# A change to a kernel

A Trainium2 kernel in raw Bass for eight cores. Each change is traced through the code before it is run; then its result is given, and at the end why.

## The inputs

From the reference program:

~~~python
kernel_name = 'mk_seq_preln_d1_jaxref_1024_4ea94b'
def setup_inputs(seed: int = 0):
    np.random.seed(seed)
    _w = jnp.asarray
    def _L0_attn_setup():
        import jax, jax.numpy as jnp
        import numpy as np
        B, T, D = (2, 2048, 1024)
        H = 16
        HD = D // H
        DL = 512
        NR = 64
        EPS = 1.1920929e-07
        def _rms_norm(x, w):
            ms = jnp.mean(jnp.square(x), axis=-1, keepdims=True)
            return x * jax.lax.rsqrt(ms + EPS) * w
        key = jax.random.key(seed)
        ks = jax.random.split(key, 10)
        s = 0.02
        return {'x': jax.random.normal(ks[0], (B, T, D), dtype=jnp.float32), 'W_DQ': jax.random.normal(ks[1], (DL, HD), dtype=jnp.float32) * s, 'W_UQ': jax.random.normal(ks[2], (HD, DL), dtype=jnp.float32) * s, 'W_DKV': jax.random.normal(ks[3], (2 * DL, HD), dtype=jnp.float32) * s, 'W_UKV': jax.random.normal(ks[4], (2 * HD, 2 * DL), dtype=jnp.float32) * s, 'W_QR': jax.random.normal(ks[5], (NR, HD), dtype=jnp.float32) * s, 'W_KR': jax.random.normal(ks[6], (NR, HD), dtype=jnp.float32) * s, 'W_O': jax.random.normal(ks[7], (HD, HD), dtype=jnp.float32) * s, 'q_norm_w': jnp.ones((HD,), dtype=jnp.float32), 'k_norm_w': jnp.ones((HD,), dtype=jnp.float32)}
    _L0_attn_in = _L0_attn_setup()
    def _L0_ffn_setup():
        import jax, jax.numpy as jnp
        import numpy as np
        N_EMBD = 1024
        N_STATE = 4096
        key = jax.random.key(seed)
        k_x, k_w1, k_b1, k_w2, k_b2 = jax.random.split(key, 5)
        x = jax.random.normal(k_x, (4, 2048, N_EMBD), dtype=jnp.float32)
        w1 = jax.random.normal(k_w1, (N_EMBD, N_STATE), dtype=jnp.float32) * (1.0 / np.sqrt(N_EMBD))
        b1 = jax.random.normal(k_b1, (N_STATE,), dtype=jnp.float32) * 0.02
        w2 = jax.random.normal(k_w2, (N_STATE, N_EMBD), dtype=jnp.float32) * (1.0 / np.sqrt(N_STATE))
        b2 = jax.random.normal(k_b2, (N_EMBD,), dtype=jnp.float32) * 0.02
        return {'x': x, 'w1': w1, 'b1': b1, 'w2': w2, 'b2': b2}
    _L0_ffn_in = _L0_ffn_setup()
    _d = {
        "L0_attn_x": _L0_attn_in["x"],
        "L0_attn_W_DQ": _L0_attn_in["W_DQ"],
        "L0_attn_W_UQ": _L0_attn_in["W_UQ"],
        "L0_attn_W_DKV": _L0_attn_in["W_DKV"],
        "L0_attn_W_UKV": _L0_attn_in["W_UKV"],
        "L0_attn_W_QR": _L0_attn_in["W_QR"],
        "L0_attn_W_KR": _L0_attn_in["W_KR"],
        "L0_attn_W_O": _L0_attn_in["W_O"],
        "L0_attn_q_norm_w": _L0_attn_in["q_norm_w"],
        "L0_attn_k_norm_w": _L0_attn_in["k_norm_w"],
        "L0_ffn_w1": _L0_ffn_in["w1"],
        "L0_ffn_b1": _L0_ffn_in["b1"],
        "L0_ffn_w2": _L0_ffn_in["w2"],
        "L0_ffn_b2": _L0_ffn_in["b2"],
    }
    _x0 = _d["L0_attn_x"]
    _d["L0_attn_x"] = jax.random.normal(jax.random.fold_in(jax.random.key(seed), 1), (32, 2048, 1024), dtype=_x0.dtype)
    del _x0
    return _d
~~~

## The kernel

This version passes the check below. Parts that the changes do not touch are left out, as marked.

~~~python
import numpy as np
import concourse.bass as bass
import concourse.mybir as mybir
from concourse.bass_utils import run_bass_kernel_spmd
from contextlib import ExitStack
F32 = mybir.dt.float32
BF16 = mybir.dt.bfloat16
AF = mybir.ActivationFunctionType
ALU = mybir.AluOpType
AX = mybir.AxisListType
B, T, D = 4, 2048, 1024
FF = 4096
H = 16
HD = 64
DL = 512
NFC = D // 128
NHC = FF // 128
NB = T // 512
NW = B * NB
NT = NW * 4
NPAIR = H // 2
# ... lines 22 to 76 stand in the diff
                    evict = None
                    continue
                yield "second", first - 1, q
                q += 1
# ... lines 81 to 102 stand in the diff
    for kind, a, k in schedule():
        if kind == "context" and k == 4 * qb_of(a) + 3:
            done.append(a)
        if kind == "slot":
            ends[a] = done
            done = []
    return ends
# ... lines 110 to 128 stand in the diff
    wdq_d = nc.dram_tensor("WDQ", [DL, HD], F32, kind="ExternalInput").ap()
    wuq_d = nc.dram_tensor("WUQ", [HD, DL], F32, kind="ExternalInput").ap()
    wdkv_d = nc.dram_tensor("WDKV", [2 * DL, HD], F32, kind="ExternalInput").ap()
# ... lines 132 to 137 left out
    w1_d = nc.dram_tensor("W1", [D, FF], F32, kind="ExternalInput").ap()
    b1_d = nc.dram_tensor("B1", [FF], F32, kind="ExternalInput").ap()
    w2_d = nc.dram_tensor("W2", [FF, D], F32, kind="ExternalInput").ap()
    b2_d = nc.dram_tensor("B2", [D], F32, kind="ExternalInput").ap()
    y_out = nc.dram_tensor("y", [B, T, D], F32, kind="ExternalOutput").ap()
    x2s = nc.dram_tensor("x2s", [B * T, D], F32, kind="Internal").ap()
    k_s = nc.dram_tensor("k_s", [B, NPAIR, 128, T], BF16, kind="Internal").ap()
    v_s = nc.dram_tensor("v_s", [B, NPAIR, 128, 16, 128], BF16, kind="Internal").ap()
    w1_s = nc.dram_tensor("w1_s", [8, 128, NFC, 512], BF16, kind="Internal").ap()
    w2_s = nc.dram_tensor("w2_s", [8, 128, 16, 256], BF16, kind="Internal").ap()
    es = ExitStack()
    with es:
# ... lines 150 to 164 left out
        b1col = sb("b1col", [128, NHC])
        bias_w = sb("bias_w", [128, 128], BF16)
        b2r = sb("b2r", [128, D], BF16)
        ps_s = ps("ps_s", [128, 1024])
        ps_t = ps("ps_t", [128, 1024])
# ... lines 170 to 172 left out
        def sem(name):
            return nc.alloc_semaphore(name)
        def sems(name, k):
            return [nc.alloc_semaphore(f"{name}{i}") for i in range(k)]
        d_w = sem("d_w")
        po_chain = sem("po_chain")
# ... lines 179 to 192 stand in the diff
        ac_lnv2 = sem("ac_lnv2")
        ac_rstd2 = sem("ac_rstd2")
        po_x2h = sem("po_x2h")
        d_x2t = sems("d_x2t", 2)
        dv_ms = sem("dv_ms")
        ac_lnr = sem("ac_lnr")
        ac_rs = sem("ac_rs")
        po_xk = sem("po_xk")
        d_xq = sems("d_xq", 2)
        d_xk = sems("d_xk", 2)
        d_vs = sems("d_vs", 2)
        ac_vt = sem("ac_vt")
        ac_k3 = sem("ac_k3")
        d_ks = sems("d_ks", 2)
        d_kl = sems("d_kl", 3)
        d_vl = sems("d_vl", 2)
        pe_s = sem("pe_s")
        dv_s = sem("dv_s")
        dv_m8 = sem("dv_m8")
        dv_hi = sem("dv_hi")
# ... lines 213 to 218 stand in the diff
        ac_rl = sem("ac_rl")
        dv_cx = sem("dv_cx")
        d_cx = sems("d_cx", 2)
        d_xp = sems("d_xp", 3)
# ... lines 223 to 228 stand in the diff
        dv_y = sem("dv_y")
        d_xr = sems("d_xr", 4)
        d_o = sems("d_o", 4)
        with ExitStack() as su:
# ... lines 233 to 250 left out
            b1_raw = tb("b1_raw", [NHC, 128])
            b2_raw = tb("b2_raw", [128, D])
            b2_hi = tb("b2_hi", [128, D], BF16)
# ... lines 254 to 256 left out
            wv_t = tb("wv_t", [HD, HD])
            t1_t = tb("t1_t", [HD, HD])
        hT = sb("hT", [128, NHC * 512], BF16)
# ... lines 260 to 266 stand in the diff
            rstd = [asb(f"rstd{i}", [128, 1], F32) for i in range(2)]
            xl2 = [asb(f"xl2{i}", [128, D], F32) for i in range(2)]
            x2h = [asb(f"x2h{i}", [128, D]) for i in range(2)]
            bst2 = [asb(f"bst2{i}", [128, 12], F32) for i in range(2)]
            mv2 = [asb(f"mv2{i}", [128, 2], F32) for i in range(2)]
            lnv2 = [asb(f"lnv2{i}", [128, 1], F32) for i in range(2)]
            rstd2 = [asb(f"rstd2{i}", [128, 1], F32) for i in range(2)]
            x2T = asb("x2T", [128, NFC * 512])
            wst = [asb(f"wst{i}", [128, 4096]) for i in range(RING)]
            xr = [asb(f"xr{i}", [128, D], F32) for i in range(4)]
            k_sb = [asb(f"k_sb{i}", [128, T]) for i in range(3)]
            v_sb = [asb(f"v_sb{i}", [128, T]) for i in range(2)]
            p_t = [asb(f"p_t{i}", [128, 1024]) for i in range(4)]
            qT = [asb(f"qT{i}", [128, NFC * 512]) for i in range(2)]
            xT = asb("xT", [128, NFC * 512])
            xkT = asb("xkT", [128, NFC * 512])
            xln = [asb(f"xln{i}", [128, D], F32) for i in range(2)]
            xq = asb("xq", [128, D])
            xk = asb("xk", [128, D])
# ... lines 286 to 294 stand in the diff
            cxT = [asb(f"cxT{i}", [128, 512]) for i in range(2)]
            mcol = [asb(f"mcol{i}", [128, 32], F32) for i in range(2)]
            m8 = asb("m8", [128, 8], F32)
            mst = [asb(f"mst{i}", [128, 512]) for i in range(2)]
            mrow = [asb(f"mrow{i}", [128, 512]) for i in range(2)]
# ... lines 300 to 305 stand in the diff
            g.memset(tri_q[:], 0.0).then_inc(po_chain, 1)
            g.memset(tri_k[:], 0.0).then_inc(po_chain, 1)
            g.memset(aux_w[:], 0.0).then_inc(po_chain, 1)
            g.wait_ge(po_chain, 4)
            g.affine_select(out=id_f[:], in_=id_f[:], compare_op=ALU.not_equal,
                            fill=1.0, base=0, pattern=[[-1, 128]],
                            channel_multiplier=1).then_inc(po_set, 1)
            g.affine_select(out=tri_q[:], in_=tri_q[:], compare_op=ALU.is_ge,
                            fill=NEG_BIG, base=0, pattern=[[-1, 128]],
                            channel_multiplier=1).then_inc(po_set, 1)
            g.affine_select(out=tri_k[:], in_=tri_k[:], compare_op=ALU.is_ge,
                            fill=NEG_BIG, base=0, pattern=[[1, 128]],
# ... lines 318 to 340 left out
            def load_x(n):
                w, tc = divmod(n, 4)
                b, qb = divmod(w, NB)
                t0 = qb * 512 + tc * 128
                g.dma_start(out=xln[n % 2][:], in_=x_in[b, t0:t0 + 128, :]
                            ).then_inc(d_x[n % 2], 16)
            def load_k(n):
                w, p = divmod(n, NPAIR)
                b, qb = divmod(w, NB)
                i = p // 2
                g.wait_ge(d_ks[i % 2], 16 * (2 * w + i // 2 + 1))
                if n >= 3:
                    g.wait_ge(ac_ex, units_before(4 * (n - 2)))
                g.dma_start(out=k_sb[n % 3][:, 0:512 * (qb + 1)],
                            in_=k_s[b, p, :, 0:512 * (qb + 1)]).then_inc(d_kl[n % 3], 16)
            def load_v(n):
                w, p = divmod(n, NPAIR)
                b, qb = divmod(w, NB)
                g.wait_ge(d_vs[0], 16 * (2 * w + 2))
                g.wait_ge(d_vs[1], 16 * (2 * w + 2))
                if n >= 2:
                    g.wait_ge(pe_pv, units_before(4 * (n - 1)))
                g.dma_start(out=v_sb[n % 2][:, 0:512 * (qb + 1)
                                            ].rearrange("p (t f) -> p t f", f=128),
                            in_=v_s[b, p, :, 0:4 * (qb + 1), :]
                            ).then_inc(d_vl[n % 2], 16)
            def load_xp(n):
                w, p = divmod(n, NPAIR)
                b, qb = divmod(w, NB)
                if n >= 3:
                    g.wait_ge(d_x2[n % 3], 16 * (n // 3))
                g.dma_start(out=xp[n % 3][:].rearrange("p (c f) -> p c f", f=128),
                            in_=x_in[b, qb * 512:(qb + 1) * 512, p * 128:(p + 1) * 128
                                     ].rearrange("(c k) f -> k c f", k=128)
                            ).then_inc(d_xp[n % 3], 16)
            def residual(n):
                w, p = divmod(n, NPAIR)
                g.wait_ge(d_cx[n % 2], 16 * (n // 2 + 1))
                g.wait_ge(d_xp[n % 3], 16 * (n // 3 + 1))
                g.tensor_tensor(out=xp[n % 3][:], in0=xp[n % 3][:], in1=cxT[n % 2][:],
                                op=ALU.add).then_inc(po_res, 1)
                g.wait_ge(po_res, n + 1)
                g.dma_start(out=x2s[w * 512:(w + 1) * 512, p * 128:(p + 1) * 128
                                    ].rearrange("(c k) f -> k c f", k=128),
                            in_=xp[n % 3][:].rearrange("p (c f) -> p c f", f=128)
                            ).then_inc(d_x2[n % 3], 16)
# ... lines 387 to 396 stand in the diff
                g.wait_ge(d_x2l[j % 2], 16 * (j // 2 + 1))
                g.wait_ge(ac_rstd2, j + 1)
                if j >= 2:
                    g.wait_ge(d_x2t[j % 2], 16 * (j // 2))
# ... lines 401 to 413 stand in the diff
                    load_k(n + 1)
                if 0 <= n < NP and qt == 3:
                    load_v(n)
                for nt in tile_at(gs, 1):
                    normalise(nt)
                    if nt + 2 < NT:
                        g.wait_ge(po_xh, nt + 1)
# ... lines 421 to 433 stand in the diff
                    g.tensor_tensor(out=xk[:].rearrange("p (h f) -> p h f", f=HD), in0=xh_h,
                                    in1=rs_h[:, :, 1:2].to_broadcast([128, H, HD]),
# ... lines 436 to 455 stand in the diff
            sy.dma_start(out=wdq_t[:].rearrange("p (c f) -> p c f", f=HD),
                         in_=wdq_d.rearrange("(c p) f -> p c f", p=128)).then_inc(d_w, 16)
            sy.dma_start(out=wuq_t[:], in_=wuq_d).then_inc(d_w, 16)
# ... lines 459 to 471 left out
                sy.dma_start(out=b2_raw[32 * r:32 * r + 1, :],
                             in_=b2_d.rearrange("(o f) -> o f", o=1)).then_inc(d_w, 16)
            def tile_of(dst, tc):
# ... lines 475 to 492 stand in the diff
                sy.dma_start(out=xr[qr][:].rearrange("p (c f) -> p c f", f=256),
                             in_=x2s[w * 512:(w + 1) * 512, qr * 256:(qr + 1) * 256
                                     ].rearrange("(c p) f -> p c f", p=128)
                             ).then_inc(d_xr[qr], 16)
            def store(w, qr):
                b, qb = divmod(w, NB)
                sy.wait_ge(dv_y, 4 * w + qr + 1)
                sy.dma_start(out=y_out[b, qb * 512:(qb + 1) * 512, qr * 256:(qr + 1) * 256
                                       ].rearrange("(c p) f -> p c f", p=128),
# ... lines 502 to 507 stand in the diff
                    load_weights(16 * gs + 8 + k // 8 - 1 + RING)
                if kind == "evict":
                    store(gs, k)
                if kind == "first" and k >= 28:
                    fetch(gs, k - 28)
                if kind != "slot":
# ... lines 514 to 522 stand in the diff
                    if m >= 2:
                        sy.wait_ge(ac_ex, units_before(4 * (m - 1)))
                    sy.dma_start_transpose(
                        out=mrow[m % 2][:].rearrange("p (c q) -> p c q", q=128),
                        in_=mst[m % 2][:]).then_inc(d_mr[m % 2], 16)
                for m in CTX_IN.get(gs - 1, ()):
# ... lines 529 to 534 left out
                for nt in tile_at(gs, 2):
                    wn, tc = divmod(nt, 4)
                    if wn > 0:
                        sy.wait_ge(ac_k3, 4 * wn)
                    x_transpose(nt, tile_of(xT, tc))
                for wf, tc in ffn_tile_at(gs, 0):
# ... lines 541 to 549 left out
                for wf, tc in ffn_tile_at(gs, 4):
                    j = wf * 4 + tc
                    sy.wait_ge(po_x2h, j + 1)
                    if wf > 0 and tc == 0:
# ... lines 554 to 567 stand in the diff
                        sy.wait_ge(ac_ex, units_before(32 * (wn - 1)))
                    sy.dma_start_transpose(out=tile_of(qT[wn % 2], tc), in_=xq[:]
                                           ).then_inc(d_xq[nt % 2], 16)
                    if wn > 0:
                        sy.wait_ge(ac_k3, 4 * wn)
                    sy.dma_start_transpose(out=tile_of(xkT, tc), in_=xk[:]
                                           ).then_inc(d_xk[nt % 2], 16)
                for wn, p in keys_at(gs):
                    b, qb = divmod(wn, NB)
                    i = p // 2
                    sy.wait_ge(ac_k3, 4 * wn + i + 1)
                    sy.dma_start(out=k_s[b, p:p + 2, :, qb * 512:(qb + 1) * 512
# ... lines 580 to 582 left out
        def pe_program(t):
            su_a, su_b = ps_t, ps_f
# ... lines 585 to 593 left out
            t.transpose(su_a[:, 384:384 + NHC], b1_raw[:], id_f[0:NHC, 0:NHC]
# ... lines 595 to 620 left out
                     ).then_inc(pe_su, 1)
            t.wait_ge(dv_su, 4)
            t.matmul(su_b[0:HD, 512:576], wkr_t[:], t1_t[:], start=True, stop=True
# ... lines 624 to 629 stand in the diff
                return ps_t
            def score_unit(gs, ci):
                n, qt = divmod(gs, 4)
                w, p = divmod(n, NPAIR)
                qb = w % NB
                u = units_before(gs) + ci
                wd = min(512, 128 * (4 * qb + qt + 1) - ci * 512)
                if qt == 0 and ci == 0:
                    t.wait_ge(d_kl[n % 3], 16 * (n // 3 + 1))
                    if p == 0:
                        for i in range(2):
# ... lines 641 to 646 stand in the diff
                                 qT[w % 2][r0:r0 + HD, p * 512 + qt * 128:p * 512 + (qt + 1) * 128],
                                 k_sb[n % 3][r0:r0 + HD, ci * 512:ci * 512 + wd],
                                 start=True, stop=ci < qb)
                if ci == qb:
                    for hi in range(2):
                        r0 = hi * HD
                        t.matmul(ps_s[:, hi * 512 + wd - 128:hi * 512 + wd], idlo[r0:r0 + HD, :],
                                 neg_q[r0:r0 + HD, :], start=False, stop=False)
                    for hi in range(2):
                        r0 = hi * HD
                        i = t.matmul(ps_s[:, hi * 512 + wd - 64:hi * 512 + wd],
# ... lines 658 to 660 left out
            def key_block(m, kb):
                w, p = divmod(m, NPAIR)
                qb = w % NB
                q0 = max(0, kb - 4 * qb) * 128
                bank = ring_bank()
                if kb == 0:
                    t.wait_ge(d_mr[m % 2], 16 * (m // 2 + 1))
                for hi in range(2):
                    r0 = hi * HD
                    t.matmul(bank[:, hi * 512 + q0:(hi + 1) * 512], aux_w[r0:r0 + HD, :],
                             mrow[m % 2][r0:r0 + HD, q0:512], start=True, stop=False)
                for hi in range(2):
                    r0 = hi * HD
                    i = t.matmul(bank[:, hi * 512 + q0:(hi + 1) * 512],
                                 k_sb[m % 3][r0:r0 + HD, kb * 128:(kb + 1) * 128],
                                 qT[w % 2][r0:r0 + HD, p * 512 + q0:(p + 1) * 512],
                                 start=False, stop=kb < 4 * qb)
                if kb >= 4 * qb:
                    for hi in range(2):
                        r0 = hi * HD
                        c0 = hi * 512 + q0
                        t.matmul(bank[:, c0:c0 + HD], idlo[r0:r0 + HD, :],
                                 neg_k[r0:r0 + HD, HD:128], start=False, stop=False)
                    for hi in range(2):
                        r0 = hi * HD
                        c0 = hi * 512 + q0
                        i = t.matmul(bank[:, c0:c0 + 128], idhi[r0:r0 + HD, :],
                                     neg_k[r0:r0 + HD, :], start=False, stop=True)
                i.then_inc(pe_t, 1)
            def context(m, kb):
                qb = qb_of(m)
                last = 4 * qb + 3
                q0 = max(0, kb - 4 * qb) * 128
                tb_n = units_before(4 * m) + kb
# ... lines 695 to 699 left out
                for hi in range(2):
                    t.matmul(ps_pv[hi * HD:(hi + 1) * HD, q0:512],
                             v_sb[m % 2][:, kb * 128 + hi * HD:kb * 128 + (hi + 1) * HD],
                             p_t[tb_n % 4][:, hi * 512 + q0:(hi + 1) * 512],
                             start=(kb == 0), stop=(kb == last))
                for hi in range(2):
                    i = t.matmul(ps_l[hi * HD:(hi + 1) * HD, q0:512], ones_w[:],
                                 p_t[tb_n % 4][:, hi * 512 + q0:(hi + 1) * 512],
                                 start=(kb == 0), stop=(kb == last))
# ... lines 709 to 725 stand in the diff
                    for i in range(2):
                        t.wait_ge(d_xk[i], 16 * (2 * wn + 2))
                for j in range(2):
                    c0 = (p0 + j) * 512
                    t.matmul(bank[:, j * 512:(j + 1) * 512], a_bd[:], xkT[:, c0:c0 + 512],
                             start=True, stop=False)
                    i = t.matmul(bank[:, j * 512:(j + 1) * 512], b_bd[:], xT[:, c0:c0 + 512],
                                 start=False, stop=True)
                i.then_inc(pe_t, 1)
            def first_layer(w, hc):
                k = w * NHC + hc
                c = 16 * w + hc // 4
                bank = (ps_f, ps_t)[hc % 4 // 2][:, hc % 2 * 512:(hc % 2 + 1) * 512]
                if hc == 0:
                    for i in range(2):
                        t.wait_ge(d_x2t[i], 16 * (2 * w + 2))
# ... lines 742 to 748 stand in the diff
                    t.wait_ge(ac_h, k - 3)
                wv = wst[c % RING][:].rearrange("p (c h) -> p c h", h=512)
                for fc in range(NFC):
                    i = t.matmul(bank, wv[:, fc, hc % 4 * 128:(hc % 4 + 1) * 128],
# ... lines 753 to 755 left out
            def second_layer(w, q):
                qr, part = divmod(q, 16)
                c = 16 * w + 8 + q // 8
# ... lines 759 to 765 stand in the diff
                    for j in range(2):
                        r0 = j * HD
                        t.matmul(ps_f[:, j * 512:(j + 1) * 512], bias_w[r0:r0 + HD, :],
                                 b2r[r0:r0 + HD, qr * 256:(qr + 1) * 256
# ... lines 770 to 772 left out
                for kc in (2 * part, 2 * part + 1):
                    for tc in range(4):
                        i = t.matmul(ps_f[:, tc * 256:(tc + 1) * 256],
                                     hT[:, kc * 512 + tc * 128:kc * 512 + (tc + 1) * 128],
                                     wst[c % RING][:, kc % 16 * 256:(kc % 16 + 1) * 256],
                                     start=False, stop=(kc == NHC - 1 and tc % 2 == 1))
                if part % 8 == 7:
                    i.then_inc(pe_y, 1)
# ... lines 781 to 786 stand in the diff
                elif kind == "context":
                    context(a, k)
                elif kind == "first":
                    first_layer(a, k)
                    taken = ac_h, a * NHC + k + 1
# ... lines 792 to 801 stand in the diff
        def dve_program(v):
            su_a, su_b = ps_t, ps_f
            v.wait_ge(pe_su, 1)
# ... lines 805 to 807 left out
            v.tensor_copy(b1col[:], su_a[:, 384:384 + NHC]).then_inc(dv_su, 1)
# ... lines 809 to 848 left out
            def ln_stats(n, x):
                if n >= 2:
                    v.wait_ge(dv_bn, n - 1)
                for half in range(2):
                    i = v.bn_stats(out=bst[n % 2][:, half * 6:half * 6 + 6],
                                   in_=x[:, half * 512:(half + 1) * 512])
# ... lines 855 to 858 left out
                v.bn_aggr(out=mv[n % 2][:], in_=bst[n % 2][:]).then_inc(dv_bn, 1)
            def ln_stats2(j):
# ... lines 861 to 863 left out
                for half in range(2):
                    i = v.bn_stats(out=bst2[j % 2][:, half * 6:half * 6 + 6],
                                   in_=xl2[j % 2][:, half * 512:(half + 1) * 512])
# ... lines 867 to 871 left out
            def row_max(m):
                nu = qb_of(m) + 1
                v.wait_ge(dv_s, units_before(4 * m + 4))
                if m > 0:
                    v.wait_ge(dv_lo, m)
                v.tensor_reduce(out=m8[:],
                                in_=mcol[m % 2][:].rearrange("p (s c) -> p s c", c=4)[:, :, 0:nu],
                                axis=AX.X, op=ALU.max).then_inc(dv_m8, 1)
# ... lines 880 to 895 left out
            for kind, a, k in schedule():
                if kind == "score":
                    n, qt = divmod(a, 4)
                    u = units_before(a) + k
                    wd = min(512, 128 * (4 * qb_of(n) + qt + 1) - k * 512)
# ... lines 901 to 903 left out
                    v.tensor_reduce(
                        out=mcol[n % 2][:].rearrange("p (s c) -> p s c", c=4
                                                     )[:, 2 * qt:2 * qt + 2, k],
                        in_=ps_s[:].rearrange("p (h c) -> p h c", c=512)[:, :, 0:wd],
                        axis=AX.X, op=ALU.max).then_inc(dv_s, 1)
                    if qt == 0 and k == 0 and n >= 1:
                        split_max(n - 1)
                    if summed is not None:
                        divide(summed)
                        summed = None
                elif kind == "context":
                    if k == 0 and summed is not None:
                        divide(summed)
                        summed = None
                    if k == 4 * qb_of(a) + 3:
                        summed = a
                elif kind == "slot":
                    if summed is not None:
                        divide(summed)
                        summed = None
                    if 0 <= a < NSLOT and a % 4 == 3:
                        row_max(a // 4)
                    if a == NSLOT:
                        split_max(NP - 1)
                    for nt in tile_at(a, 0):
                        v.wait_ge(d_x[nt % 2], 16 * (nt // 2 + 1))
# ... lines 930 to 941 stand in the diff
                    for j in range(2):
                        i = v.tensor_tensor(out=xr[k][:, j * 512:(j + 1) * 512],
                                            in0=ps_f[:, j * 512:(j + 1) * 512],
                                            in1=xr[k][:, j * 512:(j + 1) * 512], op=ALU.add)
                    i.then_inc(dv_y, 1)
        def act_program(a):
            def ln_rstd(n):
# ... lines 949 to 953 left out
                a.activation(out=lnv[n % 2][:], in_=mv[n % 2][:, 1:2], func=AF.Ln, bias=c_lneps[:]
# ... lines 955 to 967 left out
            def exp_block(m, kb, unit):
                q0 = max(0, kb - 4 * qb_of(m)) * 128
                tb_n = units_before(4 * m) + kb
                a.wait_ge(pe_t, unit + 1)
                if tb_n >= 4:
                    a.wait_ge(pe_pv, tb_n - 3)
                a.activation(
# ... lines 975 to 988 stand in the diff
                    in_=src[:, :, :, 0:128], func=AF.Square)
                a.activation(
# ... lines 991 to 1003 stand in the diff
                a.wait_ge(pe_t, unit + 1)
                if i >= 2:
                    a.wait_ge(d_ks[i % 2], 16 * (i // 2))
                a.activation(out=kst[i % 2][:], in_=ps_t[:], func=AF.Copy
                             ).then_inc(ac_k3, 1)
            def inverse_sum(m):
                a.wait_ge(pe_pv, units_before(4 * m + 4))
# ... lines 1011 to 1015 left out
            ring = 0
            for kind, b, k in schedule():
                if kind == "block":
                    exp_block(b, k, ring)
                    ring += 1
                elif kind == "context" and k == 4 * qb_of(b) + 3:
                    inverse_sum(b)
                elif kind == "slot":
                    for nt in tile_at(b, 1):
# ... lines 1025 to 1039 stand in the diff
                    a.wait_ge(pe_h, b * NHC + k + 1)
                    if k == 0 and b > 0:
                        a.wait_ge(pe_y, 8 * b)
                    a.activation(out=hT[:, k * 512:(k + 1) * 512], in_=bank[:, c0:c0 + 512],
# ... lines 1044 to 1056 left out
def kernel(L0_attn_x, L0_attn_W_DQ, L0_attn_W_UQ, L0_attn_W_DKV, L0_attn_W_UKV,
# ... lines 1058 to 1075 left out
    return np.concatenate([r["y"] for r in res.results], axis=0)
~~~

## The check

Each version is built for the chip and then run in the instruction-level simulator with its race detector on. The run must end, and the outputs must be finite and agree with the reference within bounds. A version can fail by a data race, a semaphore race, a deadlock, NaN or inf, wrong values, a read of memory that it has not written, or a refusal by the build. The simulator fills memory that was never written with NaN and refuses most reads of bytes that still belong to an earlier tile.

## Change 1, to the kernel above

~~~diff
--- before.py
+++ after.py
@@ -22,55 +22,53 @@
 NP = NW * NPAIR
 NSLOT = NP * 4
 LAG = 6
-END = NSLOT + 26
+BURST = 20
+END = NSLOT + BURST + 1
 LN_EPS = 1e-5
 RMS_EPS = 1.1920929e-07
 NEG_BIG = -1e30
 RING = 3
-EVERY = 80
-FILL = 0.87
 def qb_of(n):
     return (n // NPAIR) % NB
 def units_before(g):
     w, s = divmod(g, 32)
     b, qb = divmod(w, NB)
     return 32 * (b * 10 + qb * (qb + 1) // 2) + s * (qb + 1)
-def first_slot(k):
-    x = EVERY * (k + 1) + 28
-    b, r = divmod(x, 10 * 32)
-    qb = max(q for q in range(NB) if 16 * q * (q + 1) <= r)
-    g = 32 * (NB * b + qb) + (r - 16 * qb * (qb + 1)) // (qb + 1)
-    return max(g, 32 * (k + 1) + 22)
+def steps_in(gs):
+    ns = qb_of(gs // 4) + 1 if 0 <= gs < NSLOT else 0
+    m = (gs - LAG) // 4
+    nk = qb_of(m) + 1 if 0 <= m < NP else 0
+    return ns, nk, max(ns, nk, 1)
 def schedule():
     late = []
     first = 0
     q = 64
     evict = None
-    credit = 0.0
+    credit = fill = 0.0
     for gs in range(-32, END):
-        ns = qb_of(gs // 4) + 1 if 0 <= gs < NSLOT else 0
+        ns, nk, steps = steps_in(gs)
         m, part = divmod(gs - LAG, 4)
-        nk = qb_of(m) + 1 if 0 <= m < NP else 0
-        for i in range(max(ns, nk, 1)):
+        for i in range(steps):
             if i < ns:
                 yield "score", gs, i
             if i < nk:
                 yield "block", m, part * nk + i
                 late.append((m, part * nk + i))
-            if len(late) > 1 or (late and nk == 0):
+            while late and (nk == 0 or len(late) > (2 if late[0][1] == 0 else 1)):
                 yield ("context",) + late.pop(0)
-            credit = min(credit + FILL, 1.9)
+            credit = min(credit + fill, 3)
             if evict is not None:
                 yield ("evict",) + evict
                 evict = None
-            elif q < 64 and credit >= 1:
+            while evict is None and q < 64 and credit >= 1:
                 yield "second", first - 1, q
                 credit -= 1
                 q += 1
                 if q % 16 == 0:
                     evict = first - 1, q // 16 - 1
         yield "slot", gs, 0
-        if first < NW - 1 and gs == first_slot(first):
+        w, s = divmod(gs, 32)
+        if s == BURST:
             while q < 64 or evict is not None:
                 if evict is not None:
                     yield ("evict",) + evict
@@ -81,22 +79,19 @@
                 if q % 16 == 0:
                     evict = first - 1, q // 16 - 1
             for hc in range(NHC):
-                yield "first", first, hc
-            first += 1
-            q = 0
-    if evict is not None:
-        yield ("evict",) + evict
-    while q < 64:
+                if w > 0:
+                    yield "first", first, hc
+                if hc % 2 == 1 and w + 1 < NW:
+                    yield "project", (w + 1) * 4 + hc // 8, hc // 2 % 4
+            if w > 0:
+                first += 1
+                q = 0
+                credit = 0.0
+                fill = 68 / sum(steps_in(g)[2] for g in range(gs + 1, gs + 33))
+    for q in range(64):
         yield "second", first - 1, q
-        q += 1
-        if q % 16 == 0:
-            yield "evict", first - 1, q // 16 - 1
-    for hc in range(NHC):
-        yield "first", first, hc
-    for q in range(64):
-        yield "second", first, q
         if q % 16 == 15:
-            yield "evict", first, q // 16
+            yield "evict", first - 1, q // 16
 def context_slots():
     ends = {}
     done = []
@@ -110,19 +105,22 @@
 CTX_IN = context_slots()
 def tile_at(g, k):
     w, s = divmod(g, 32)
-    tc, r = divmod(s - k, 5)
+    tc, r = divmod(s - k, 4)
     if r == 0 and 0 <= tc < 4 and w + 1 < NW:
         yield (w + 1) * 4 + tc
+def scaled_at(g, k):
+    w, s = divmod(g, 32)
+    if 0 <= s - BURST - 1 - k < 4 and w + 1 < NW:
+        yield (w + 1) * 4 + s - BURST - 1 - k
 def ffn_tile_at(g, k):
-    for w in range(NW):
-        start = first_slot(w) - 11 if w + 1 < NW else NSLOT + 11
-        tc, r = divmod(g - start - k, 2)
-        if r == 0 and 0 <= tc < 4:
-            yield w, tc
+    w, s = divmod(g, 32)
+    tc, r = divmod(s - 9 - k, 2)
+    if r == 0 and 0 <= tc < 4 and w > 0:
+        yield w - 1, tc
 def keys_at(g):
     w, s = divmod(g, 32)
-    if 26 <= s < 30 and w + 1 < NW:
-        yield w + 1, 2 * (s - 26)
+    if 27 <= s < 31 and w + 1 < NW:
+        yield w + 1, 2 * (s - 27)
 def build_program():
     nc = bass.Bass("TRN2", target_bir_lowering=False)
     x_in = nc.dram_tensor("x", [B, T, D], F32, kind="ExternalInput").ap()
@@ -179,14 +177,13 @@
         po_set = sem("po_set")
         pe_su = sem("pe_su")
         dv_su = sem("dv_su")
-        d_wc = sem("d_wc")
         d_x = sems("d_x", 2)
         dv_bs = sem("dv_bs")
         dv_bn = sem("dv_bn")
         ac_lnv = sem("ac_lnv")
         ac_rstd = sem("ac_rstd")
         po_xh = sem("po_xh")
-        d_xt = sems("d_xt", 2)
+        d_xt = sems("d_xt", 4)
         d_x2l = sems("d_x2l", 2)
         dv_bs2 = sem("dv_bs2")
         dv_bn2 = sem("dv_bn2")
@@ -213,6 +210,7 @@
         dv_lo = sem("dv_lo")
         d_mr = sems("d_mr", 2)
         pe_t = sem("pe_t")
+        pe_pj = sem("pe_pj")
         ac_ex = sem("ac_ex")
         pe_pv = sem("pe_pv")
         ac_ll = sem("ac_ll")
@@ -223,6 +221,8 @@
         po_res = sem("po_res")
         d_x2 = sems("d_x2", 3)
         d_ws = sems("d_ws", RING)
+        d_wc = sems("d_wc", RING)
+        d_sc = sems("d_sc", RING)
         pe_h = sem("pe_h")
         ac_h = sem("ac_h")
         pe_y = sem("pe_y")
@@ -260,7 +260,7 @@
         with ExitStack() as att:
             def asb(name, shape, dt=BF16):
                 return att.enter_context(nc.sbuf_tensor(name, shape, dt))
-            xh = [asb(f"xh{i}", [128, D]) for i in range(2)]
+            xh = [asb(f"xh{i}", [128, D]) for i in range(4)]
             bst = [asb(f"bst{i}", [128, 12], F32) for i in range(2)]
             mv = [asb(f"mv{i}", [128, 2], F32) for i in range(2)]
             lnv = [asb(f"lnv{i}", [128, 1], F32) for i in range(2)]
@@ -286,9 +286,9 @@
             sq = asb("sq", [128, 2 * D])
             vtok = [asb(f"vtok{i}", [128, D]) for i in range(2)]
             kst = [asb(f"kst{i}", [128, 1024]) for i in range(2)]
-            ms = asb("ms", [128, 32], F32)
-            lnr = asb("lnr", [128, 32], F32)
-            rs = asb("rs", [128, 32], F32)
+            ms = asb("ms", [128, 128], F32)
+            lnr = asb("lnr", [128, 128], F32)
+            rs = asb("rs", [128, 128], F32)
             xp = [asb(f"xp{i}", [128, 512], F32) for i in range(3)]
             rl = asb("rl", [128, 512], F32)
             cx = [asb(f"cx{i}", [128, 512]) for i in range(2)]
@@ -300,6 +300,11 @@
         def consumed(c):
             w, j = divmod(c, 16)
             return (pe_h, 32 * w + 4 * j + 4) if j < 8 else (pe_y, 8 * w + j - 7)
+        def arrived(c):
+            r = c % RING
+            if c < 16:
+                return d_wc[r], 16 * (c // RING + 1)
+            return d_ws[r], 16 * (c // RING - (15 - r) // RING)
         POSET = 21
         def pool_program(g):
             g.memset(id_f[:], 0.0).then_inc(po_chain, 1)
@@ -387,10 +392,10 @@
             def normalise(n):
                 g.wait_ge(d_x[n % 2], 16 * (n // 2 + 1))
                 g.wait_ge(ac_rstd, n + 1)
-                if n >= 2:
-                    g.wait_ge(d_xt[n % 2], 16 * (n // 2))
-                    g.wait_ge(po_xk, n - 1)
-                g.tensor_scalar(out=xh[n % 2][:], in0=xln[n % 2][:], scalar1=mv[n % 2][:, 0:1],
+                if n >= 4:
+                    g.wait_ge(d_xt[n % 4], 16 * (n // 4))
+                    g.wait_ge(po_xk, n - 3)
+                g.tensor_scalar(out=xh[n % 4][:], in0=xln[n % 2][:], scalar1=mv[n % 2][:, 0:1],
                                 scalar2=rstd[n % 2][:], op0=ALU.subtract, op1=ALU.mult
                                 ).then_inc(po_xh, 1)
             def normalise2(j):
@@ -401,13 +406,35 @@
                 g.tensor_scalar(out=x2h[j % 2][:], in0=xl2[j % 2][:], scalar1=mv2[j % 2][:, 0:1],
                                 scalar2=rstd2[j % 2][:], op0=ALU.subtract, op1=ALU.mult
                                 ).then_inc(po_x2h, 1)
+            def cast_weights(c):
+                if c >= 16:
+                    return
+                if c >= RING:
+                    g.wait_ge(d_sc[c % RING], 16 * (c // RING))
+                    g.wait_ge(*consumed(c - RING))
+                if c < 8:
+                    src = w1_d[:, c * 512:(c + 1) * 512]
+                    ne = 512
+                else:
+                    qr, half = divmod(c - 8, 2)
+                    src = w2_d[half * 2048:(half + 1) * 2048, qr * 256:(qr + 1) * 256]
+                    ne = 256
+                g.dma_start(out=wst[c % RING][:].rearrange("p (c e) -> p c e", e=ne),
+                            in_=src.rearrange("(c p) e -> p c e", p=128)
+                            ).then_inc(d_wc[c % RING], 16)
             load_x(0)
             load_x(1)
             for kind, gs, k in schedule():
+                if kind == "first" and k % 4 == 1 and gs == 0:
+                    cast_weights(k // 4 - 1 + RING)
+                if kind == "second" and k % 8 == 2 and gs == 0:
+                    cast_weights(8 + k // 8 - 1 + RING)
                 if kind != "slot":
                     continue
                 w, s = divmod(gs, 32)
                 n, qt = divmod(gs, 4)
+                if 16 <= gs < 16 + RING - 1:
+                    cast_weights(gs - 16)
                 if 1 <= n <= NP and qt == 0:
                     load_xp(n - 1)
                 if -1 <= n < NP - 1 and qt == 2:
@@ -421,13 +448,14 @@
                         load_x(nt + 2)
                 for wf, tc in ffn_tile_at(gs, 3):
                     normalise2(wf * 4 + tc)
-                for nt in tile_at(gs, 9):
-                    g.wait_ge(ac_rs, nt + 1)
+                for nt in scaled_at(gs, 0):
+                    wn, tc = divmod(nt, 4)
+                    g.wait_ge(ac_rs, wn + 1)
                     if nt >= 1:
                         g.wait_ge(d_xq[(nt - 1) % 2], 16 * ((nt - 1) // 2 + 1))
                         g.wait_ge(d_xk[(nt - 1) % 2], 16 * ((nt - 1) // 2 + 1))
-                    xh_h = xh[nt % 2][:].rearrange("p (h f) -> p h f", f=HD)
-                    rs_h = rs[:].rearrange("p (h k) -> p h k", k=2)
+                    xh_h = xh[nt % 4][:].rearrange("p (h f) -> p h f", f=HD)
+                    rs_h = rs[:, tc * 32:(tc + 1) * 32].rearrange("p (h k) -> p h k", k=2)
                     g.tensor_tensor(out=xq[:].rearrange("p (h f) -> p h f", f=HD), in0=xh_h,
                                     in1=rs_h[:, :, 0:1].to_broadcast([128, H, HD]),
                                     op=ALU.mult)
@@ -436,20 +464,6 @@
                                     op=ALU.mult).then_inc(po_xk, 1)
                 for m in CTX_IN.get(gs - 2, ()):
                     residual(m)
-                if -24 <= gs < -8:
-                    j = gs + 24
-                    if j < 8:
-                        g.dma_start(out=w1_s[j].rearrange("p c h -> c p h"),
-                                    in_=w1_d[:, j * 512:(j + 1) * 512
-                                             ].rearrange("(c p) h -> c p h", p=128)
-                                    ).then_inc(d_wc, 16)
-                    else:
-                        qr, half = divmod(j - 8, 2)
-                        g.dma_start(out=w2_s[j - 8].rearrange("p c e -> c p e"),
-                                    in_=w2_d[half * 2048:(half + 1) * 2048,
-                                             qr * 256:(qr + 1) * 256
-                                             ].rearrange("(c p) e -> c p e", p=128)
-                                    ).then_inc(d_wc, 16)
             for i in range(4):
                 g.wait_ge(d_o[i], 16 * NW)
         def sync_program(sy):
@@ -475,18 +489,31 @@
                 return dst[:].rearrange("p (c q) -> p c q", q=512)[:, :, tc * 128:(tc + 1) * 128]
             def x_transpose(n, dst):
                 sy.wait_ge(po_xh, n + 1)
-                sy.dma_start_transpose(out=dst, in_=xh[n % 2][:]).then_inc(d_xt[n % 2], 16)
+                sy.dma_start_transpose(out=dst, in_=xh[n % 4][:]).then_inc(d_xt[n % 4], 16)
+            def store_weights(c):
+                dst = w1_s[c] if c < 8 else w2_s[c - 8]
+                sy.wait_ge(*arrived(c))
+                sy.dma_start(out=dst.rearrange("p c e -> p (c e)"), in_=wst[c % RING][:]
+                             ).then_inc(d_sc[c % RING], 16)
             def load_weights(c):
-                if c >= 16 * NW:
+                if not 16 <= c < 16 * NW:
                     return
                 w, j = divmod(c, 16)
-                if c == 0:
-                    sy.wait_ge(d_wc, 16 * 16)
-                if c >= RING:
-                    sy.wait_ge(*consumed(c - RING))
+                if w == 1:
+                    for o in (c - RING, c - 16):
+                        if o < 16:
+                            sy.wait_ge(d_sc[o % RING], 16 * (o // RING + 1))
+                sy.wait_ge(*consumed(c - RING))
                 src = w1_s[j] if j < 8 else w2_s[j - 8]
                 sy.dma_start(out=wst[c % RING][:], in_=src.rearrange("p c e -> p (c e)")
                              ).then_inc(d_ws[c % RING], 16)
+            def store_values(nt):
+                wn, tc = divmod(nt, 4)
+                b, qb = divmod(wn, NB)
+                sy.wait_ge(ac_vt, 4 * nt + 4)
+                sy.dma_start(out=v_s[b, :, :, qb * 4 + tc, :].rearrange("r k f -> k r f"),
+                             in_=vtok[nt % 2][:].rearrange("p (r f) -> p r f", f=128)
+                             ).then_inc(d_vs[nt % 2], 16)
             def fetch(w, qr):
                 if w > 0:
                     sy.wait_ge(d_o[qr], 16 * w)
@@ -502,6 +529,12 @@
                              in_=xr[qr][:].rearrange("p (c f) -> p c f", f=256)
                              ).then_inc(d_o[qr], 16)
             for kind, gs, k in schedule():
+                if kind == "first" and k % 4 == 0 and gs == 0:
+                    store_weights(k // 4)
+                if kind == "second" and k % 8 == 0 and gs == 0:
+                    store_weights(8 + k // 8)
+                if kind == "project" and k == 3:
+                    store_values(gs)
                 if kind == "first" and k % 4 == 1:
                     load_weights(16 * gs + k // 4 - 1 + RING)
                 if kind == "second" and k % 8 == 2:
@@ -514,9 +547,6 @@
                     continue
                 w, s = divmod(gs, 32)
                 n, qt = divmod(gs, 4)
-                if gs == 24:
-                    load_weights(0)
-                    load_weights(1)
                 if 1 <= n <= NP and qt == 0:
                     m = n - 1
                     sy.wait_ge(dv_lo, m + 1)
@@ -554,14 +584,7 @@
                         sy.wait_ge(pe_h, wf * NHC)
                     sy.dma_start_transpose(out=tile_of(x2T, tc), in_=x2h[j % 2][:]
                                            ).then_inc(d_x2t[j % 2], 16)
-                for nt in tile_at(gs, 7):
-                    wn, tc = divmod(nt, 4)
-                    b, qb = divmod(wn, NB)
-                    sy.wait_ge(ac_vt, 4 * nt + 4)
-                    sy.dma_start(out=v_s[b, :, :, qb * 4 + tc, :].rearrange("r k f -> k r f"),
-                                 in_=vtok[nt % 2][:].rearrange("p (r f) -> p r f", f=128)
-                                 ).then_inc(d_vs[nt % 2], 16)
-                for nt in tile_at(gs, 10):
+                for nt in scaled_at(gs, 1):
                     wn, tc = divmod(nt, 4)
                     sy.wait_ge(po_xk, nt + 1)
                     if wn >= 2:
@@ -624,6 +647,7 @@
                      ).then_inc(pe_su, 1)
             t.wait_ge(dv_su, 7)
             taken = None
+            projected = None
             def ring_bank():
                 if taken is not None:
                     t.wait_ge(*taken)
@@ -641,6 +665,8 @@
                             t.wait_ge(d_xq[i], 16 * (2 * w + 2))
                 if u >= 1:
                     t.wait_ge(dv_s, u)
+                if projected is not None:
+                    t.wait_ge(*projected)
                 for hi in range(2):
                     r0 = hi * HD
                     i = t.matmul(ps_s[:, hi * 512:hi * 512 + wd],
@@ -709,17 +735,20 @@
                 i.then_inc(pe_pv, 1)
             def project(nt, r):
                 wn, tc = divmod(nt, 4)
-                bank = ring_bank()
                 if r == 0:
-                    t.wait_ge(d_xt[nt % 2], 16 * (nt // 2 + 1))
+                    t.wait_ge(d_xt[tc], 16 * (wn + 1))
+                    if tc == 0 and wn > 0:
+                        t.wait_ge(dv_s, units_before(32 * (wn - 1) + BURST + 1))
+                if 4 * nt + r > 0:
+                    t.wait_ge(ac_vt, 4 * nt + r)
                 for j in range(2):
                     c0 = (2 * r + j) * 512 + tc * 128
                     for hi in range(2):
                         r0 = hi * HD
-                        i = t.matmul(bank[:, hi * 512 + j * 192:hi * 512 + (j + 1) * 192],
+                        i = t.matmul(ps_s[:, hi * 512 + j * 192:hi * 512 + (j + 1) * 192],
                                      xT[r0:r0 + HD, c0:c0 + 128],
                                      wqkv[r0:r0 + HD, :], start=True, stop=True)
-                i.then_inc(pe_t, 1)
+                i.then_inc(pe_pj, 1)
             def keys(wn, p0):
                 bank = ring_bank()
                 if p0 == 0:
@@ -742,7 +771,7 @@
                     if w > 0:
                         t.wait_ge(dv_y, 4 * w)
                 if hc % 4 == 0:
-                    t.wait_ge(d_ws[c % RING], 16 * (c // RING + 1))
+                    t.wait_ge(*arrived(c))
                 if hc == 2:
                     ring_bank()
                 if hc >= 4:
@@ -759,7 +788,7 @@
                 if q == 0:
                     t.wait_ge(ac_h, (w + 1) * NHC)
                 if q % 8 == 0:
-                    t.wait_ge(d_ws[c % RING], 16 * (c // RING + 1))
+                    t.wait_ge(*arrived(c))
                 if part == 0:
                     if qr > 0:
                         t.wait_ge(dv_y, 4 * w + qr)
@@ -781,6 +810,10 @@
             for kind, a, k in schedule():
                 if kind == "score":
                     score_unit(a, k)
+                    projected = None
+                elif kind == "project":
+                    project(a, k)
+                    projected = ac_vt, 4 * a + k + 1
                 elif kind == "block":
                     key_block(a, k)
                     taken = ac_ex, units_before(4 * a) + k + 1
@@ -792,10 +825,6 @@
                 elif kind == "second":
                     second_layer(a, k)
                 elif kind == "slot":
-                    for r in range(4):
-                        for nt in tile_at(a, 3 + r):
-                            project(nt, r)
-                            taken = ac_vt, 4 * nt + r + 1
                     for wn, p0 in keys_at(a):
                         keys(wn, p0)
                         taken = ac_k3, 4 * wn + p0 // 2 + 1
@@ -930,12 +959,13 @@
                         ln_stats(nt, xln[nt % 2])
                     for wf, tc in ffn_tile_at(a, 2):
                         ln_stats2(wf * 4 + tc)
-                    for nt in tile_at(a, 7):
-                        v.wait_ge(ac_vt, 4 * nt + 4)
-                        if nt > 0:
-                            v.wait_ge(ac_lnr, nt)
-                        v.tensor_reduce(out=ms[:], in_=sq[:].rearrange("p (h f) -> p h f", f=HD),
-                                        axis=AX.X, op=ALU.add).then_inc(dv_ms, 1)
+                elif kind == "project" and k == 3:
+                    v.wait_ge(ac_vt, 4 * a + 4)
+                    if a % 4 == 0 and a > 0:
+                        v.wait_ge(ac_lnr, a // 4)
+                    v.tensor_reduce(out=ms[:, a % 4 * 32:(a % 4 + 1) * 32],
+                                    in_=sq[:].rearrange("p (h f) -> p h f", f=HD),
+                                    axis=AX.X, op=ALU.add).then_inc(dv_ms, 1)
                 elif kind == "evict":
                     v.wait_ge(pe_y, 8 * a + 2 * k + 2)
                     v.wait_ge(d_xr[k], 16 * (a + 1))
@@ -975,14 +1005,14 @@
                     out=p_t[tb_n % 4][:].rearrange("p (h q) -> p h q", q=512)[:, :, q0:512],
                     in_=ps_t[:].rearrange("p (h q) -> p h q", q=512)[:, :, q0:512],
                     func=AF.Exp).then_inc(ac_ex, 1)
-            def projected(nt, r, unit):
-                a.wait_ge(pe_t, unit + 1)
+            def projected(nt, r):
+                a.wait_ge(pe_pj, 4 * nt + r + 1)
                 if r == 0:
                     if nt >= 1:
                         a.wait_ge(dv_ms, nt)
                     if nt >= 2:
                         a.wait_ge(d_vs[nt % 2], 16 * (nt // 2))
-                src = ps_t[:].rearrange("p (h c) -> p h c", c=512)[:, :, 0:384
+                src = ps_s[:].rearrange("p (h c) -> p h c", c=512)[:, :, 0:384
                                                   ].rearrange("p h (j e) -> p h j e", e=192)
                 a.activation(
                     out=sq[:, r * 512:(r + 1) * 512].rearrange("p (j h e) -> p h j e", h=2, e=128),
@@ -991,13 +1021,13 @@
                     out=vtok[nt % 2][:, r * 256:(r + 1) * 256].rearrange(
                         "p (j h e) -> p h j e", h=2, e=64),
                     in_=src[:, :, :, 128:192], func=AF.Copy).then_inc(ac_vt, 1)
-            def rms(nt):
-                a.wait_ge(dv_ms, nt + 1)
+            def rms(wn):
+                a.wait_ge(dv_ms, 4 * wn + 4)
+                if wn > 0:
+                    a.wait_ge(po_xk, 4 * wn)
                 a.activation(out=lnr[:], in_=ms[:], func=AF.Ln, bias=c_rmseps[:],
                              scale=1.0 / HD).then_inc(ac_lnr, 1)
-                a.wait_ge(ac_lnr, nt + 1)
-                if nt > 0:
-                    a.wait_ge(po_xk, nt)
+                a.wait_ge(ac_lnr, wn + 1)
                 a.activation(out=rs[:], in_=lnr[:], func=AF.Exp, scale=-0.5).then_inc(ac_rs, 1)
             def combined(wn, p0, unit):
                 i = 4 * wn + p0 // 2
@@ -1025,15 +1055,14 @@
                         ln_rstd(nt)
                     for wf, tc in ffn_tile_at(b, 3):
                         ln_rstd2(wf * 4 + tc)
-                    for r in range(4):
-                        for nt in tile_at(b, 3 + r):
-                            projected(nt, r, ring)
-                            ring += 1
-                    for nt in tile_at(b, 8):
-                        rms(nt)
+                    for nt in scaled_at(b, 0):
+                        if nt % 4 == 0:
+                            rms(nt // 4)
                     for wn, p0 in keys_at(b):
                         combined(wn, p0, ring)
                         ring += 1
+                elif kind == "project":
+                    projected(b, k)
                 elif kind == "first":
                     bank = (ps_f, ps_t)[k % 4 // 2]
                     c0 = k % 2 * 512
~~~

### Trace

1. Hunks in order.
- Schedule: END, BURST, `steps_in`, `fill`, two-deep `late`, first layer and new `project` events at s == 20, tail.
- `tile_at` spacing 4, `scaled_at`, `ffn_tile_at` at s = 9, `keys_at` at 27..30.
- Semaphores: `d_xt` x4, `pe_pj`, `d_wc`/`d_sc` x RING.
- Buffers: `xh` x4, `ms`/`lnr`/`rs` 128 wide.
- `arrived`; Pool `normalise`, `cast_weights`, scaled tiles; old DRAM casts removed.
- SP: `store_weights`, `load_weights`, `store_values`.
- PE: project into `ps_s`. DVE: per-window `ms`. ACT: `projected` from `ps_s`, `rms` per window.

2. Does the schedule emit every layer once? The range is -32..NSLOT+20. At gs = -12 (w = -1, s = 20) only `project` comes, tiles 0..3, because hc//8 is 0..3 and hc//2%4 is the quarter. At w = 1, first = 0; at w = NW, first = NW-1, then the tail gives `second` for `first - 1` = NW-1. For w = NW, `w + 1 < NW` stops projections. The flush before each burst empties q and evict. All engines iterate the same generator.

3. Deeper `late`: can `p_t` (4 buffers) deadlock? With nk = 1: (m,0) stays, (m,1) makes two with head kb 0 and stays, (m,2) makes three and two are popped. At block tb, contexts through at least tb-3 have been issued. Exp needs `pe_pv >= tb_n - 3`, which is contexts through tb-4. For `p_t` PE waits only on the exp of a block that it has already issued, so this order advances.

4. `ps_s` gains ACT as a reader. Score to project: `t.wait_ge(dv_s, units_before(32 * (wn - 1) + BURST + 1))` covers every score through slot 20 of window wn-1, and the burst follows that slot. For wn = 0 no score has run; printed setup uses `ps_t`, `ps_f`. Project to project: `ac_vt >= 4*nt + r`. Project to score: `projected = ac_vt, 4*a+k+1` is waited by the next `score_unit`, including the one at gs = 0 (ac_vt 16). ACT waits `pe_pj >= 4*nt + r + 1`. hi = 0 writes bank 0 columns 0..383 and hi = 1 writes bank 1, so the two row tiles never share a bank; each matmul is a complete start/stop, and the Trainium skill's PSUM page says the start flag clears bits, not data.

5. Do `pe_t` and `ring` agree? PE now raises `pe_t` in `key_block` and `keys`; ACT bumps `ring` in `exp_block` and `combined`. Both drop projection. `taken` also drops it, right because `ps_t` is no longer used there.

6. `xh[n % 4]`: normalise n >= 4 waits `d_xt[n % 4] >= 16*(n//4)` (transpose of n-4) and `po_xk >= n-3` (scaling of n-4). For n = 4, at s = 1 of the next window, tile 0 was scaled at s = 21. PE's `d_xt[tc] >= 16*(wn+1)` matches n%4 = tc. xT is written at s = 2,6,10,14 and read at 20 and 27..30; the next write waits `ac_k3 >= 4*wn`.

7. `ms`: DVE writes 32 columns per tile, and sq is 2048/64 = 32 sums. The first tile waits `ac_lnr >= wn`. ACT reads after `dv_ms >= 4*wn+4`, and overwrites `rs` after `po_xk >= 4*wn`. Pool waits `ac_rs >= wn+1` and reads slice tc. `sq` is reused after `dv_ms >= nt`, `vtok` after `d_vs`. Could the `d_vs` wait block ACT for ever? SP's `store_values(nt-2)` stands earlier in the same event order and needs only ac_vt 4*(nt-2)+4. It advances.

8. Keys: scaling s = 21..24, transposes 22..25, keys 27..30, first `load_k` of the next window at s = 30 needing, of that window's key stores, only the one from s = 27. qT, xkT, xT waits are kept.

9. Weight ring. Slots 16 and 17 cast c = 0,1; first k = 1 casts 2, k = 5 casts 3, k = 29 casts 9; second k = 2 casts 10, k = 42 casts 15. From c = 3, Pool waits `d_sc[c%3] >= 16*(c//3)` (store of c-3) and `consumed(c-3)`. Stores: c = 0 at first k = 0, c = 2 at k = 8, c = 9 at second k = 8, all after their casts in event order. PE at q = 24 needs c = 11, cast at k = 10 once q 0..7 have raised pe_y to 1: no cycle.
The cast goes from fp32 DRAM to bf16 SBUF on the Pool queue, the one the Trainium skill's DMA page requires for a cast. Shapes are 8x512 and 16x256 per partition, matching `w1_s[c]` and `w2_s[c-8]`.

10. `arrived`: c = 16, r = 1: 5 - 14//3 = 1; c = 17: 5 - 4 = 1; c = 18: 6 - 5 = 1; first loads, right. Load 16 runs at second k = 50, waits for stores 13 and 0 and for consumed(13) = pe_y 6. Load 18 waits for stores 15 and 2. Over window 1, `c - 16` covers all sixteen stores, so later DRAM reads are ordered. Each `d_sc` and `d_wc` has one DMA in flight, since cast c+3 waits for store c.

11. FFN input. The last context of pair 8w-1 is popped at s = 6, its transpose issues at s = 7, the residual at s = 8, and the x2s load at s = 9; transposes end at s = 19, before the burst. The x2s load's waits are in left-out lines. `ps_f` is protected by `dv_y >= 4*w`, hT by `pe_y >= 8*b`.

12. Space. hT 32768; xh 8192; small LN tiles 256; xl2 8192; x2h 4096; x2T 8192; wst 24576; xr 16384; k_sb 12288; v_sb 8192; p_t 8192; qT 16384; xT, xkT, xln 24576; xq, xk 4096; sq, vtok, kst 12288; ms/lnr/rs 1536; xp 6144; rl, cx, cxT 6144; mcol, m8 288; mst, mrow 4096: 206880. Adding b1col, bias_w, b2r (2432) gives 209312 of about 212,800 bytes, leaving about 3,500 for the constants in left-out lines. Seven 128-wide bf16 constants (1792), wqkv 384, ones_w 128 and two eps columns come to about 2310 if the fp32 identity and the triangular masks live in the setup scope. That cannot be settled from the printed lines; nothing printed exceeds the limit.

13. Weighing. No ordering or counting fault appeared. The riskiest new access is ACT's read of `ps_s`, closed by `t.wait_ge(*projected)` and the `dv_s` wait. The remaining doubt is the tight SBUF total, then unseen waits. The forecast is a pass.

Verdict before the run: it passes the check (chance of passing: 75 in 100).

### Result

The version passed the check. It also gave the right result on a Trainium2 chip.

## Why change 1 passed

A near version failed with a semaphore race:

~~~text
SemaphoreRace: SP (I-51988) increments semaphore 112:d_xt0 from 16 to 32 and is not ordered after PE (I-103)'s wait for it >= 16, which can be met by SP (I-51984) (incremented it to 16) and also by this update: on hardware the wait may pass after either.
~~~

From that version to this one (the hunks that bear on the fault; 4 others are left out):

~~~diff
--- before.py
+++ after.py
@@ -184,5 +184,5 @@
         ac_rstd = sem("ac_rstd")
         po_xh = sem("po_xh")
-        d_xt = sems("d_xt", 2)
+        d_xt = sems("d_xt", 4)
         d_x2l = sems("d_x2l", 2)
         dv_bs2 = sem("dv_bs2")
@@ -222,4 +222,5 @@
         d_x2 = sems("d_x2", 3)
         d_ws = sems("d_ws", RING)
+        d_wc = sems("d_wc", RING)
         d_sc = sems("d_sc", RING)
         pe_h = sem("pe_h")
@@ -300,4 +301,9 @@
             w, j = divmod(c, 16)
             return (pe_h, 32 * w + 4 * j + 4) if j < 8 else (pe_y, 8 * w + j - 7)
+        def arrived(c):
+            r = c % RING
+            if c < 16:
+                return d_wc[r], 16 * (c // RING + 1)
+            return d_ws[r], 16 * (c // RING - (15 - r) // RING)
         POSET = 21
         def pool_program(g):
@@ -388,5 +394,5 @@
                 g.wait_ge(ac_rstd, n + 1)
                 if n >= 4:
-                    g.wait_ge(d_xt[n % 2], 16 * (n // 2 - 1))
+                    g.wait_ge(d_xt[n % 4], 16 * (n // 4))
                     g.wait_ge(po_xk, n - 3)
                 g.tensor_scalar(out=xh[n % 4][:], in0=xln[n % 2][:], scalar1=mv[n % 2][:, 0:1],
@@ -731,5 +737,5 @@
                 wn, tc = divmod(nt, 4)
                 if r == 0:
-                    t.wait_ge(d_xt[nt % 2], 16 * (nt // 2 + 1))
+                    t.wait_ge(d_xt[tc], 16 * (wn + 1))
                     if tc == 0 and wn > 0:
                         t.wait_ge(dv_s, units_before(32 * (wn - 1) + BURST + 1))
~~~

The easiest place to break was the transpose semaphore. Transposes of one window's four tiles are issued at s = 2, 6, 10 and 14, but PE now reads them all in the burst after slot 20.

The near version kept two semaphores, `d_xt[n % 2]`. Tiles 0 and 2 both raise `d_xt0`, to 16 and then 32, and PE's `16 * (nt // 2 + 1)` wait for tile 0 was not ordered before tile 2's increment. The message states the rule: a wait for 16 that either update can meet is a race. It names `d_xt0`, PE and two SP updates; the counts, to 16 and then from 16 to 32, are the first two raises of `d_xt0`, so these are tiles 0 and 2.

The kernel before the change was protected because `normalise` waited, from n = 2, for `d_xt[n % 2]` to reach `16 * (n // 2)`, which puts tile n's increment after tile n-2's and is enough alone. It also waited `po_xk >= n - 1`, so tile n-2 had been projected and scaled before tile n. Four `xh` buffers loosen the second wait to `n - 3` from n = 4, and the near version loosened the first to `16 * (n // 2 - 1)` from n = 4.

This version gives each tile of a window its own semaphore: `d_xt[n % 4]`, waited as `d_xt[tc], 16 * (wn + 1)`. The next increment of that semaphore is tile n+4, whose `normalise` waits `po_xk` for tile n's scaling, which follows PE's projection; SP then waits `po_xh`. Each increment therefore follows the wait for the previous one. The `d_wc` and `arrived` hunks in the diff concern the weight ring, which the message does not name.

The trace in hindsight. The forecast was right. Step 6 decided it: it matched `d_xt[tc] >= 16*(wn+1)` to n%4 and cited the `po_xk` and `ac_k3` waits. It treated these as buffer protection and a matching count, and did not ask whether a later increment could meet an earlier wait, which is the near version's fault. Step 13 named `ps_s` as the riskiest access instead.

Recounted: the 206880 and 209312 byte totals, the `arrived` values of 1, and the casts and stores through c = 15 all hold.

Step 12 rested on guessed constants and step 11 partly on left-out waits; the result settles that the build fits and that the simulator found no fault in those waits.

To carry over. When a change adds buffers and delays the consumer past several producers, check every semaphore those producers share: where a wait for an earlier count could also be met by a later increment, order that increment after the wait or after the increments which that wait counted, or give each in-flight buffer its own semaphore.
